# A change to a kernel

A Trainium2 kernel in raw Bass. Each change is traced through the code before it is run; then its result is given, and at the end why.

## The inputs

From the reference program:

~~~python
kernel_name = 'mk_conv_attn_hybrid_d2_conv_nchw512_r2_86bd14'
~~~

The reference program's inputs, by name, type and shape:

~~~text
x: float32 [4, 256, 32, 32]
L0_conv_norm_gamma: float32 [256]
L0_conv_norm_beta: float32 [256]
L0_conv_wq: float32 [256, 256]
L0_conv_bq: float32 [256]
L0_conv_wk: float32 [256, 256]
L0_conv_bk: float32 [256]
L0_conv_wv: float32 [256, 256]
L0_conv_bv: float32 [256]
L0_conv_wp: float32 [256, 256]
L0_conv_bp: float32 [256]
L1_attn_q_w: float32 [256, 256]
L1_attn_k_w: float32 [256, 256]
L1_attn_v_w: float32 [256, 256]
L1_attn_o_w: float32 [256, 256]
L1_attn_gate_w: float32 [512, 256]
L1_attn_up_w: float32 [512, 256]
L1_attn_down_w: float32 [256, 512]
L1_attn_norm1_w: float32 [256]
L1_attn_norm2_w: float32 [256]
L1_ffn_gate_w: float32 [8, 256]
L1_ffn_w1: float32 [8, 1024, 256]
L1_ffn_b1: float32 [8, 1024]
L1_ffn_w2: float32 [8, 256, 1024]
L1_ffn_b2: float32 [8, 256]
~~~

## The kernel

This version passes the check below. Parts that the changes do not touch are left out, as marked.

~~~python
from contextlib import ExitStack
import concourse.bass as bass
from concourse import mybir
F32 = mybir.dt.float32
F32R = mybir.dt.float32r
F16 = mybir.dt.float16
U32 = mybir.dt.uint32
ALU = mybir.AluOpType
ACT = mybir.ActivationFunctionType
AX = mybir.AxisListType
P = 128
B = 4
C = 256
T = 1024
CC = C // P
GROUP = 8
QB = T // P
# ... lines 18 to 21 left out
class Scope:
# ... lines 23 to 25 left out
    def sb(self, name, shape, dt=F32):
        return self.ctx.enter_context(self.nc.sbuf_tensor(f"{self.tag}_{name}", shape, dt))
    def ps(self, name, shape, dt=F32):
        return self.ctx.enter_context(self.nc.psum_tensor(f"{self.tag}_{name}", shape, dt))
    def sem(self, name):
        sem = self.ctx.enter_context(self.nc.semaphore(f"{self.tag}_{name}"))
# ... lines 32 to 39 left out
def make_constants(nc, ident, ident_h, group_mean):
    with ExitStack() as ctx:
        s = Scope(nc, ctx, "const")
        filled, selected = s.sem("filled"), s.sem("selected")
        with nc.Block() as block:
            @block.gpsimd
            def _(pool):
# ... lines 47 to 59 left out
                pool.tensor_copy(ident_h[:, :], ident[:, :]).then_inc(selected, 1)
                pool.wait_ge(selected, 4)
        s.clear()
def prepare_weights(nc, tag, units, ident, further=()):
    with ExitStack() as ctx:
# ... lines 65 to 67 left out
        turned = [s.ps(f"turned{i}", [P, 512]) for i in range(3)]
        loaded = [s.sem(f"loaded{i}") for i in range(3)]
        turned_full, unit_read, hi_done, lo_done = (s.sem(n) for n in ("turned_full", "unit_read", "hi_done", "lo_done"))
# ... lines 71 to 74 left out
        with nc.Block() as block:
            @block.sync
            def _(sp):
                for u, (w, _, _) in enumerate(units):
                    if u >= 3:
                        sp.wait_ge(unit_read, u - 2)
                    sp.dma_start(view(u), w.rearrange("(o p) i -> p o i", p=P)).then_inc(loaded[u % 3], 16)
                for dst, src, sem in further:
                    sp.dma_start(dst, src, allow_slow_non_contiguous=dst.shape[-1] < P).then_inc(sem, 16)
            @block.tensor
            def _(pe):
                for n, (u, k) in enumerate(strips):
# ... lines 87 to 89 left out
                    if n >= 3:
                        pe.wait_ge(lo_done, n - 2)
                    for o in range(w.shape[0] // P):
                        last = pe.transpose(turned[n % 3][:, o * P:(o + 1) * P], view(u)[:, o, k * P:(k + 1) * P], ident[:, :])
                    last.then_inc(turned_full, 1)
                    if k == w.shape[1] // P - 1:
                        pe.wait_ge(turned_full, n + 1)
                        pe.sem_inc(unit_read, 1)
            @block.scalar
            def _(act):
                for n, (u, k) in enumerate(strips):
                    w, hi, _ = units[u]
                    act.wait_ge(turned_full, n + 1)
                    act.activation(hi[:, k, :], turned[n % 3][:, 0:w.shape[0]], ACT.Copy).then_inc(hi_done, 1)
            @block.vector
            def _(dve):
                for n, (u, k) in enumerate(strips):
                    w, hi, lo = units[u]
                    dve.wait_ge(hi_done, n + 1)
                    dve.tensor_tensor(lo[:, k, :], turned[n % 3][:, 0:w.shape[0]], hi[:, k, :].bitcast(F32),
                                      ALU.subtract).then_inc(lo_done, 1)
                dve.wait_ge(lo_done, len(strips))
# ... lines 112 to 187 left out
def conv_attention(nc, xs, x1, scale, shift, norm, fills, ident, w, bias, bias_loaded):
# ... lines 189 to 191 left out
    with ExitStack() as ctx:
# ... lines 193 to 204 left out
        turned = s.ps("turned", [P, QB, P])
# ... lines 206 to 223 left out
        with nc.Block() as block:
            @block.sync
            def _(sp):
                for dst, src, sem in fills:
                    sp.dma_start(dst, src).then_inc(sem, 16)
                with sp.Fori(0, B) as b:
                    sp.wait_ge(unit_done, (b + 1) * UNITS)
                    sp.dma_start(x1[b].rearrange("(c p) t -> p c t", p=P), xs[:, b, :, :]).then_inc(stored, 16)
                sp.wait_ge(stored, 16 * B)
                for _, _, sem in fills:
                    sp.wait_ge(sem, 16)
            @block.tensor
            def _(pe):
# ... lines 237 to 267 left out
                def turn(b, i):
                    pe.wait_ge(probs_ready, b * QB + i + 1)
                    pe.wait_ge(pt_lo_done, b * QB + i)
                    for j in range(QB):
                        last = pe.transpose(turned[:, j, :], probs[i % 2][:, j * P:(j + 1) * P], ident[:, :])
                    last.then_inc(turned_full, 1)
# ... lines 274 to 310 left out
                pe.wait_ge(bias_loaded, 64)
# ... lines 312 to 321 left out
            def _(act):
# ... lines 323 to 328 left out
                def exps(b, i):
                    act.wait_ge(neg_done, b * QB + i + 1)
                    act.wait_ge(turned_full, b * QB + max(i - 1, 0))
                    act.activation(probs[i % 2][:, :], score[i % 2][:, :], ACT.Exp, bias=negmax[:, i:i + 1], scale=SCALE,
                                   accum_out=rowsum[:, i:i + 1]).then_inc(exp_done, 1)
                def pt(b, i):
                    act.wait_ge(turned_full, b * QB + i + 1)
                    act.wait_ge(av_done, b * NG)
                    act.activation(pt_hi[:, i // GQ, :, i % GQ * P:(i % GQ + 1) * P], turned[:, :, :], ACT.Copy).then_inc(pt_hi_done, 1)
# ... lines 338 to 363 left out
                act.wait_ge(bias_loaded, 64)
# ... lines 365 to 370 left out
            def _(dve):
# ... lines 372 to 391 left out
                def pt(b, i):
                    dve.wait_ge(pt_hi_done, b * QB + i + 1)
                    qs = slice(i % GQ * P, (i % GQ + 1) * P)
                    dve.tensor_tensor(pt_lo[:, i // GQ, :, qs], turned[:, :, :], pt_hi[:, i // GQ, :, qs].bitcast(F32), ALU.subtract).then_inc(pt_lo_done, 1)
# ... lines 396 to 439 left out
                dve.wait_ge(bias_loaded, 64)
# ... lines 441 to 447 left out
D = C
# ... lines 449 to 457 left out
def token_block(nc, x1, t2, ident, ident_h, weights, norm1_w, norm2_w):
# ... lines 459 to 467 left out
    with ExitStack() as ctx:
# ... lines 469 to 471 left out
        xin = [s.sb(f"xin{i}", [P, CC, 2 * P]) for i in range(2)]
# ... lines 473 to 483 left out
        n1, n2 = s.sb("n1", [P, D]), s.sb("n2", [P, D])
# ... lines 485 to 495 left out
        junk, junk_qk = s.sb("junk", [P, D]), s.sb("junk_qk", [P, D])
        squares = [probs[:, i, 2:4, :] for i in range(2)]
        bank = s.ps("bank", [P, 8, 512])
# ... lines 499 to 506 left out
        names = tuple(f"w{n}_loaded" for n in range(len(weights))) + (
                 "w_full", "w_hi", "w_lo", "half_inv", "half_attn", "half_hi", "half_lo", "consts", "xin0", "xin1", "norm_loaded", "x_full", "x_copied", "stats_done", "front_scal", "front_act", "late_scal", "late_act", "res_done", "u_done", "h_done",
                 "hsq_done", "h_full", "hT_hi", "hT_lo", "qkv_full", "qk_copied", "v_copied", "gsq_done", "fac_done",
# ... lines 510 to 512 left out
                 "ff_hi_done", "ff_lo_done", "down_full", "o_added", "t2_done", "t2_stored", "log_done", "alpha_done", "passed")
        S = {n: s.sem(n) for n in names}
# ... lines 515 to 517 left out
        def split_of(n):
            unit, k = strips[n]
            if unit < 3:
                return *(part[:, k, unit * D:(unit + 1) * D] for part in w["qkv"]), D
            return *(part[:, k, :] for part in w[("gate", "up", "down", "o")[unit - 3]]), weights[unit].shape[0]
# ... lines 523 to 528 left out
        with nc.Block() as block:
            @block.gpsimd
            def _(pool):
                pool.memset(ones[:, :], 1.0).then_inc(S["consts"], 1)
                pool.memset(mask[:, :], 1.0).then_inc(S["consts"], 1)
                for slot in range(2):
                    pool.memset(stack[:, slot, :, :, :, 3, :], 0.0).then_inc(S["consts"], 1)
                pool.wait_ge(S["consts"], 4)
                pool.affine_select(out=mask[:, :], in_=mask[:, :], compare_op=ALU.is_ge, fill=0.0, base=0,
                                   pattern=[[1, P]], channel_multiplier=-1).then_inc(S["consts"], 1)
                for slot in range(2):
                    pool.memset(stack[:, slot, 0, :, :, 3, 2:4], 1.0).then_inc(S["consts"], 1)
                    pool.memset(stack[:, slot, 1, :, :, 3, 0:2], 1.0).then_inc(S["consts"], 1)
                def second_high(b):
                    for pr in range(PAIRS):
                        pool.wait_ge(S["stack_hi"], b * 3 * PAIRS + (3 * pr + 1))
                        pool.sem_inc(S["passed"], 1)
# ... lines 546 to 548 left out
                with pool.Fori(1, B) as b:
                    second_high(b)
            CONSTS = 9
            @block.sync
            def _(sp):
                def load(b, pr):
                    if not isinstance(b, int) or b or pr > 1:
                        sp.wait_ge(S["x_full"], b * PAIRS + (pr - 1))
                    sp.dma_start(xin[pr % 2][:, :, :], x1[b].rearrange("(c p) (n q) -> n p c q", p=P, q=2 * P)[pr]).then_inc(S[f"xin{pr % 2}"], 16)
                def store(b):
                    for pr in range(PAIRS):
                        sp.wait_ge(S["t2_done"], b * PAIRS + (pr + 1))
                        sp.dma_start(t2.rearrange("(b n t p) d -> b n p t d", p=P, t=2, n=PAIRS)[b, pr],
                                     res[:, 2 * pr:2 * pr + 2, :]).then_inc(S["t2_stored"], 16)
                def load_weight(n):
                    sp.dma_start(staged[n], weights[n].rearrange("(o p) i -> p o i", p=P)).then_inc(S[f"w{n}_loaded"], 16)
# ... lines 565 to 570 left out
                for dst, src in ((n1, norm1_w), (n2, norm2_w)):
                    sp.dma_start(dst[:, :], src.rearrange("(a d) -> a d", a=1).to_broadcast((P, D))).then_inc(S["norm_loaded"], 16)
                for n in range(3, len(weights)):
                    load_weight(n)
                with sp.Fori(1, B) as b:
# ... lines 576 to 579 left out
                sp.wait_ge(S["t2_stored"], 16 * PAIRS * B)
            @block.tensor
            def _(pe):
                def x_turned(b, pr):
                    pe.wait_ge(S[f"xin{pr % 2}"], 16 * (b * (PAIRS // 2) + (pr // 2 + 1)))
# ... lines 585 to 588 left out
                    for t in range(2):
                        for c in range(CC):
                            last = pe.transpose(bank[:, 4 + pr % 2, (t * CC + c) * P:(t * CC + c + 1) * P],
                                                xin[pr % 2][:, c, t * P:(t + 1) * P], ident[:, :])
                    last.then_inc(S["x_full"], 1)
                def h_turned(b, pr):
# ... lines 595 to 603 left out
                    last.then_inc(S["h_full"], 1)
# ... lines 605 to 616 left out
                def stacks(b, pr):
                    for n in range(4 * pr, 4 * pr + 4):
# ... lines 619 to 630 left out
                        out = bank[:, stack_bank(n), :].bitcast(F16)
                        for hh in range(H):
                            last = pe.transpose(out[:, hh * P:(hh + 1) * P],
                                                stack[:, pr % 2, side, t % 2, hh, :, :], ident_h[:, :])
# ... lines 635 to 686 left out
                def output(b, pr, nb=None):
# ... lines 688 to 695 left out
                    for t in range(2):
                        toks = slice((2 * pr + t) * P, (2 * pr + t + 1) * P)
                        last = split_product(pe, bank[:, o_bank(pr), t * D:(t + 1) * D],
# ... lines 699 to 707 left out
                def gate(b, n):
# ... lines 709 to 712 left out
                    for i in range(2):
                        wh, wl = w[("gate", "up")[i]]
# ... lines 715 to 718 left out
                def down(b, pr, nb=None):
                    wh, wl = w["down"]
                    g = pr // 2
                    pe.wait_ge(S["ff_lo_done"], b * 2 * FC + (g + 1) * FC)
                    if g == 1:
                        pe.wait_ge(S["t2_done"], b * PAIRS + (pr - 1))
                        if nb is not None:
                            pe.wait_ge(S[("qT_done", "kT_done")[pr % 2]], nb * NT + 4)
                    else:
                        pe.wait_ge(S["h2T_lo"], (b + 1) * PAIRS)
                    for t in range(2):
                        own = slice((2 * pr + t) % 4 * P, ((2 * pr + t) % 4 + 1) * P)
                        last = split_product(pe, bank[:, 4 + pr % 2, t * D:(t + 1) * D],
                                             [(ff_hi[:, f, own], ff_lo[:, f, own], wh[:, f, :], wl[:, f, :]) for f in range(FC)])
                    last.then_inc(S["down_full"], 1)
# ... lines 734 to 760 left out
                def late(b, nb):
# ... lines 762 to 781 left out
                    down(b, 0)
                    qkv(nb, 6)
                    qkv(nb, 7)
                    down(b, 1)
# ... lines 786 to 791 left out
                    down(b, 2, nb)
                    stacks(nb, 2)
                    down(b, 3, nb)
                    stacks(nb, 3)
                def last_late(b):
# ... lines 797 to 807 left out
                    down(b, 0)
                    down(b, 1)
                    for n in range(5, 8):
                        gate(b, n)
                    down(b, 2)
                    down(b, 3)
                pe.wait_ge(S["consts"], CONSTS)
# ... lines 815 to 817 left out
                with pe.Fori(1, B - 1) as b:
# ... lines 819 to 823 left out
            def _(act):
# ... lines 825 to 839 left out
                def h_high(b, pr):
                    act.wait_ge(S["h_full"], b * PAIRS + (pr + 1))
# ... lines 842 to 916 left out
                def q_turned(b, pr):
                    for t in (2 * pr, 2 * pr + 1):
                        act.wait_ge(S["stack_full"], b * 2 * NT + 2 * t + 1)
                        act.activation(qkT[:, 0, :, t * P:(t + 1) * P],
                                       bank[:, stack_bank(2 * t), :].bitcast(F16).rearrange("p (h q) -> p h q", h=H), ACT.Copy).then_inc(S["qT_done"], 1)
# ... lines 922 to 931 left out
                def weight_high(n):
                    hi, _, rows = split_of(n)
                    act.wait_ge(S["w_full"], n + 1)
                    act.activation(hi, bank[:, n % 4, 0:rows], ACT.Copy).then_inc(S["w_hi"], 1)
# ... lines 936 to 1029 left out
                act.wait_ge(S["consts"], CONSTS)
# ... lines 1031 to 1033 left out
                with act.Fori(1, B - 1) as b:
# ... lines 1035 to 1039 left out
            def _(dve):
# ... lines 1041 to 1045 left out
                def statistics(b):
# ... lines 1047 to 1052 left out
                    dve.sem_inc(S["passed"], 1)
# ... lines 1054 to 1081 left out
                def v_copy(b, t):
                    dve.wait_ge(S["qkv_full"], b * 2 * NT + (2 * t + 2))
                    dve.tensor_copy(v[:, t, :], bank[:, 7, 0:D]).then_inc(S["v_copied"], 1)
# ... lines 1085 to 1135 left out
                def scale_qk(b, pr):
                    ts = slice(2 * pr, 2 * pr + 2)
                    dve.tensor_tensor(qk[:, ts, :, :].rearrange("p t s d -> p (t s) d"), qk[:, ts, :, :].rearrange("p t s d -> p (t s) d"),
                                      fac[:, ts, :].rearrange("p t s -> p (t s)").rearrange("p (n a) -> p n a", a=1).to_broadcast((P, 4, D)), ALU.mult).then_inc(S["scaled"], 1)
# ... lines 1140 to 1216 left out
                def mean_square(b, half):
                    dve.wait_ge(S["x2sq_done"], b * NT + (half + 1) * NT // 2)
                    ts = slice(half * NT // 2, (half + 1) * NT // 2)
                    dve.tensor_scalar(mean_sq[:, ts], hsq2[:, ts], 1.0 / D, F32_EPS, ALU.mult, ALU.add).then_inc(LS, 1)
# ... lines 1221 to 1246 left out
                def k_turned(b, n):
# ... lines 1248 to 1250 left out
                    dve.tensor_copy(qkT[:, 1, :, n // 2 * P:(n // 2 + 1) * P],
                                    bank[:, stack_bank(n), :].bitcast(F16).rearrange("p (h q) -> p h q", h=H)).then_inc(S["kT_done"], 1)
# ... lines 1253 to 1266 left out
                def weight_low(n):
                    hi, lo, rows = split_of(n)
                    dve.wait_ge(S["w_hi"], n + 1)
                    dve.tensor_tensor(lo, bank[:, n % 4, 0:rows], hi.bitcast(F32), ALU.subtract).then_inc(S["w_lo"], 1)
# ... lines 1271 to 1388 left out
                dve.wait_ge(S["consts"], CONSTS)
# ... lines 1390 to 1392 left out
                with dve.Fori(1, B - 1) as b:
                    attention(b, b + 1)
                    late(b, b + 1)
                attention(B - 1, None)
                last_late(B - 1)
                dve.wait_ge(S["t2_done"], B * PAIRS)
E_N = 8
HID = 1024
HC = HID // P
TILES = B * T // P
TOPK = 2
# ... lines 1404 to 1410 stand in the diff
AHEAD = 1
def route(nc, t2, rows, ident, gate_w, w1, w2, w1T, w2T, expert_of):
    PER = TILES // TURNS
    CH = 4
    BANKS = 8
    each = AHEAD * BANKS // TURNS
    own = {i * PER // each: [divmod(a * each + i, BANKS) for a in range(TURNS)] for i in range(each)}
    with ExitStack() as ctx:
        s = Scope(nc, ctx, "route")
        xrow = s.sb("xrow", [P, TILES, ROW], F16)
        tok = [s.sb(f"tok{i}", [P, PER, D]) for i in range(2)]
        natural = s.sb("natural", [P, CH, 4 * D])
        gT = s.sb("gT", [P, CC, E_N])
        xT = s.sb("xT", [P, 2, CC, P])
        stats, mv = s.sb("stats", [P, PER, 6]), s.sb("mv", [P, PER, 2])
        va, vb = s.sb("va", [P, PER]), s.sb("vb", [P, PER])
        top, idx = s.sb("top", [P, PER, 8]), s.sb("idx", [P, PER, 8], U32)
        logit = s.sb("logit", [P, PER, E_N])
        idxf = s.sb("idxf", [P, TILES, TOPK])
        oh = s.sb("oh", [P, TOPK, TILES, E_N])
        member = s.sb("member", [P, TILES, E_N])
        before = s.sb("before", [P, P])
        all_ones = s.sb("all_ones", [P, P])
        iota_e = s.sb("iota_e", [P, E_N])
        iota_t = s.sb("iota_t", [P, TILES // GT])
        iota_s = s.sb("iota_s", [1, GROUPS])
        within, total = s.sb("within", [P, TILES, E_N]), s.sb("total", [P, TILES, E_N])
        scan = s.sb("scan", [P, 2, TILES, E_N])
        cmp = s.sb("cmp", [P, E_N, TILES // GT])
        groups_e = s.sb("groups_e", [P, E_N])
# ... lines 1441 to 1447 stand in the diff
        pbank = s.ps("pbank", [P, 2, TILES * E_N])
        names = ("consts", "gate_loaded", "tok0", "tok1", "chunk0", "chunk1", "chunk2", "chunk3", "w_full", "w_hi", "w_lo",
                 "stats_done", "var_done", "root_done", "rstd_done", "x_done", "x_hi", "x_lo", "xT_full", "xT_copied",
                 "logit_full", "logit_copied", "top_done", "idx_done", "plan", "counted", "exp_done", "choice_kept", "weights_set",
                 "pos_done", "scattered0", "scattered1", "map_done")
        S = {n: s.sem(n) for n in names}
        w1_v = w1.rearrange("e (a o p) d -> e a p o d", a=2, p=P)
        w2_v = w2.rearrange("e (a p) h -> e a p h", p=P)
        t2_v = t2.rearrange("(a t p) d -> a p t d", p=P, t=PER)
        def wdest(e, n):
            c, half = n // 2, n % 2
            if c < 2:
                return tuple(w1T[:, e, part, half, c * 512:(c + 1) * 512] for part in range(2))
            return tuple(w2T[:, e, part, half * 4:(half + 1) * 4, (c - 2) * P:(c - 1) * P] for part in range(2))
# ... lines 1462 to 1464 left out
        with nc.Block() as block:
            @block.gpsimd
            def _(pool):
                def load(a):
                    pool.dma_start(tok[a % 2][:, :, :], t2_v[a]).then_inc(S[f"tok{a % 2}"], 16)
                load(0)
                load(1)
                pool.memset(before[:, :], 1.0).then_inc(S["consts"], 1)
                pool.memset(all_ones[:, :], 1.0).then_inc(S["consts"], 1)
                pool.iota(iota_e[:, :], pattern=[[1, E_N]], base=0, channel_multiplier=0, allow_small_or_imprecise_dtypes=True).then_inc(S["consts"], 1)
# ... lines 1475 to 1481 stand in the diff
                    pool.wait_ge(S["x_lo"], a - 1)
                    pool.wait_ge(S["xT_full"], (a - 1) * PER)
                    load(a)
                for k in range(TOPK):
                    pool.wait_ge(S["pos_done"], k + 1)
                    pool.wait_ge(S["weights_set"], 1)
                    for half in range(2):
                        ts = range(half * TILES // 2, (half + 1) * TILES // 2)
                        if k:
                            pool.wait_ge(S[f"scattered{half}"], k * len(ts) * 16)
                            own = slice(ts.start, ts.stop)
                            pool.tensor_copy(xrow[:, own, 2 * D + 2:2 * D + 4].bitcast(F32)[:, :, 0], wt[:, k, own]).then_inc(S["weights_set"], 1)
                            pool.wait_ge(S["weights_set"], 2 + half)
                        for t in ts:
                            pool.indirect_dma_start(rows, bass.IndirectOffsetOnAxis(ap=pos[:, k, t:t + 1], axis=0),
# ... lines 1497 to 1503 stand in the diff
                    src = w1_v[e, c] if c < 2 else w2_v[e, c - 2]
                    dst = natural[:, c, :].rearrange("p (o d) -> p o d", d=D) if c < 2 else natural[:, c, :]
                    sp.dma_start(dst, src).then_inc(S[f"chunk{c}"], 16)
                for k in range(CC):
                    sp.dma_start(gT[:, k, :], gate_w[:, k * P:(k + 1) * P].rearrange("e p -> p e"), allow_slow_non_contiguous=True).then_inc(S["gate_loaded"], 16)
                for c in range(CH):
                    chunk(0, c)
                with sp.Fori(0, E_N - 1) as e:
                    for c in range(CH):
                        sp.wait_ge(S["w_full"], e * BANKS + (2 * c + 2))
                        chunk(e + 1, c)
            @block.scalar
            def _(act):
# ... lines 1517 to 1523 left out
                for a in range(TURNS):
                    for i in range(PER):
# ... lines 1526 to 1528 left out
                        act.activation(xT[:, i % 2, :, :], xbank[i % 2][:, 0:CC * P].rearrange("p (c q) -> p c q", c=CC), ACT.Copy).then_inc(S["xT_copied"], 1)
                        if i == 0:
                            act.wait_ge(S["x_done"], (a + 1) * PER)
                            act.activation(xrow[:, a * PER:(a + 1) * PER, 0:D], tok[a % 2][:, :, :], ACT.Copy, scale=GAIN).then_inc(S["x_hi"], 1)
# ... lines 1533 to 1538 left out
                with act.Fori(AHEAD, E_N) as e:
# ... lines 1540 to 1542 left out
            def _(pe):
                def weight(e, n):
# ... lines 1545 to 1549 left out
                    for i in range(4):
                        src = natural[:, c, i * D + half * P:i * D + (half + 1) * P] if c < 2 else natural[:, c, (half * 4 + i) * P:(half * 4 + i + 1) * P]
                        last = pe.transpose(wbank[n % 4][:, i * P:(i + 1) * P], src, ident[:, :])
                    last.then_inc(S["w_full"], 1)
                def logits(a, i):
# ... lines 1555 to 1557 left out
                    for k in range(CC):
                        last = pe.matmul(lbank[:, i, :], xT[:, i % 2, k, :], gT[:, k, :], start=k == 0, stop=k == CC - 1)
                    last.then_inc(S["logit_full"], 1)
                pe.wait_ge(S["gate_loaded"], 16 * CC)
                for a in range(TURNS):
                    for i in range(PER):
# ... lines 1564 to 1566 left out
                        for k in range(CC):
                            last = pe.transpose(xbank[i % 2][:, k * P:(k + 1) * P], tok[a % 2][:, i, k * P:(k + 1) * P], ident[:, :])
# ... lines 1569 to 1574 left out
                pe.wait_ge(S["consts"], CONSTS)
# ... lines 1576 to 1579 left out
                with pe.Fori(AHEAD, E_N) as e:
# ... lines 1581 to 1583 left out
            def _(dve):
# ... lines 1585 to 1588 left out
                def variance(a):
                    dve.wait_ge(S[f"tok{a % 2}"], 16 * (a // 2 + 1))
                    for i in range(PER):
                        dve.bn_stats(stats[:, i, :], tok[a % 2][:, i, :]).then_inc(S["stats_done"], 1)
# ... lines 1593 to 1597 left out
                def normalise(a):
# ... lines 1599 to 1601 left out
                    for i in range(PER):
                        dve.tensor_scalar(tok[a % 2][:, i, :], tok[a % 2][:, i, :], mv[:, i, 0:1], va[:, i:i + 1], ALU.subtract, ALU.mult).then_inc(S["x_done"], 1)
                def low_parts(a):
                    dve.wait_ge(S["x_hi"], a + 1)
                    rs = slice(a * PER, (a + 1) * PER)
                    dve.scalar_tensor_tensor(xrow[:, rs, D:2 * D], tok[a % 2][:, :, :], GAIN, xrow[:, rs, 0:D], ALU.mult, ALU.subtract).then_inc(S["x_lo"], 1)
# ... lines 1608 to 1635 left out
                dve.wait_ge(S["consts"], CONSTS)
                for k in range(TOPK):
                    dve.tensor_tensor(oh[:, k, :, :], idxf[:, :, k:k + 1].to_broadcast((P, TILES, E_N)),
                                      iota_e[:, :].rearrange("p (a e) -> p a e", a=1).to_broadcast((P, TILES, E_N)), ALU.is_equal).then_inc(S["map_done"], 1)
# ... lines 1640 to 1647 left out
                wfield = xrow[:, :, 2 * D + 2:2 * D + 4].bitcast(F32)
                dve.tensor_copy(wfield[:, :, 0], wt[:, 0, :]).then_inc(S["weights_set"], 1)
                dve.wait_ge(S["counted"], 2)
                dve.tensor_copy(within[:, :, :], pbank[:, 0, :].rearrange("p (t e) -> p t e", e=E_N)).then_inc(plan, 1)
                dve.tensor_copy(total[:, :, :], pbank[:, 1, :].rearrange("p (t e) -> p t e", e=E_N)).then_inc(plan, 1)
                dve.wait_ge(plan, 8)
                dve.tensor_copy(scan[:, 0, :, :], total[:, :, :]).then_inc(plan, 1)
                n, step, at = 9, 1, 0
                while step < TILES:
                    dve.wait_ge(plan, n)
                    dve.tensor_copy(scan[:, 1 - at, 0:step, :], scan[:, at, 0:step, :]).then_inc(plan, 1)
                    dve.tensor_tensor(scan[:, 1 - at, step:TILES, :], scan[:, at, step:TILES, :], scan[:, at, 0:TILES - step, :], ALU.add).then_inc(plan, 1)
                    n, step, at = n + 2, step * 2, 1 - at
                dve.wait_ge(plan, n)
                dve.tensor_tensor(cmp[:, :, :], scan[:, at, TILES - 1, :].rearrange("p (e a) -> p e a", a=1).to_broadcast((P, E_N, TILES // GT)),
                                  iota_t[:, :].rearrange("p (a t) -> p a t", a=1).to_broadcast((P, E_N, TILES // GT)), ALU.is_gt).then_inc(plan, 1)
# ... lines 1664 to 1672 left out
                n, step, ea = n + 1, 1, 0
                while step < E_N:
                    dve.wait_ge(plan, n)
                    dve.tensor_copy(esc[:, 1 - ea, 0:step], esc[:, ea, 0:step]).then_inc(plan, 1)
                    dve.tensor_tensor(esc[:, 1 - ea, step:E_N], esc[:, ea, step:E_N], esc[:, ea, 0:E_N - step], ALU.add).then_inc(plan, 1)
                    n, step, ea = n + 2, step * 2, 1 - ea
                dve.wait_ge(plan, n)
                ends = esc[0:1, ea, 0:E_N - 1]
                dve.tensor_tensor(cmp_s[:, :, :], iota_s[:, :].rearrange("p (s a) -> p s a", a=1).to_broadcast((1, GROUPS, E_N - 1)),
                                  ends.rearrange("p (a e) -> p a e", a=1).to_broadcast((1, GROUPS, E_N - 1)), ALU.is_ge).then_inc(plan, 1)
# ... lines 1683 to 1685 left out
                dve.tensor_reduce(sum_s[:, :], cmp_s[:, :, :], AX.X, ALU.add).then_inc(plan, 1)
                dve.scalar_tensor_tensor(within[:, :, :], esc[:, 1 - ea, :].rearrange("p (a e) -> p a e", a=1).to_broadcast((P, TILES, E_N)), float(GS),
# ... lines 1688 to 1690 left out
                dve.tensor_copy(expert_of[:, :], sum_s[:, :]).then_inc(plan, 1)
                n += 1
                for k in range(TOPK):
                    dve.tensor_tensor(oh[:, k, :, :], oh[:, k, :, :], within[:, :, :], ALU.mult).then_inc(plan, 1)
                    n += 1
                    dve.wait_ge(plan, n)
                    dve.tensor_reduce(posf[:, :], oh[:, k, :, :], AX.X, ALU.add).then_inc(plan, 1)
                    n += 1
                    dve.wait_ge(plan, n)
                    dve.tensor_copy(pos[:, k, :], posf[:, :]).then_inc(S["pos_done"], 1)
                    dve.wait_ge(S["pos_done"], k + 1)
# ... lines 1702 to 1726 stand in the diff
            with eng.Fori(0, (GROUPS - 3) // 4) as i:
                for r in range(4):
                    step(i * 4 + (3 + r), (3 + r) % 4)
        assert (GROUPS - 3) % 4 == 0
        def early(j, n):
            return isinstance(j, int) and j < n
        with nc.Block() as block:
            @block.sync
            def _(sp):
                sp.dma_start(b1T[:, :, :], b1.rearrange("e (c p) -> p e c", p=P), allow_slow_non_contiguous=True).then_inc(S["bias_loaded"], 16)
# ... lines 1737 to 1745 stand in the diff
                def step(j, r):
                    pool.wait_ge(S["y_done"], j + 1)
                    if not early(j, 1):
                        pool.wait_ge(S["added"], j * (16 * GT))
                    pool.sem_inc(S["passed"], 1)
                    for t in range(GT):
                        pool.indirect_dma_start(acc, bass.IndirectOffsetOnAxis(ap=meta[r][:, t, 0:1].bitcast(U32), axis=0),
                                                y[r % 2][:, t, :], None, compute_op=ALU.add).then_inc(S["added"], 16)
                all_tiles(pool, step)
                pool.wait_ge(S["added"], GROUPS * 16 * GT)
            @block.tensor
# ... lines 1757 to 1783 stand in the diff
                            last.then_inc(S["h_full"], 1)
                def down(j, r):
                    q, e = r % 2, expert(j)
                    pe.wait_ge(S["lo_done"], j + 1)
                    if not early(j, 2):
                        pe.wait_ge(S["ysum_done"], j - 1)
                    for t in range(GT):
                        n = 0
                        for c in range(HC):
                            for hp, wp in ((0, 0), (0, 1), (1, 0)):
                                last = pe.matmul(ybank[q][:, t, :], (hid_hi, hid_lo)[hp][q][:, c, t * P:(t + 1) * P], w2T[:, e, wp, c, :],
                                                 start=n == 0, stop=n == 3 * HC - 1)
# ... lines 1796 to 1815 stand in the diff
                act.wait_ge(S["bias_loaded"], 32)
                def step(j, r):
                    q = r % 2
                    e = act.value_load(expert_of[0:1, bass.ds(j, 1)], min_val=0, max_val=E_N - 1)
                    if not early(j, 2):
                        act.wait_ge(S["lo_done"], j - 1)
                    for c in range(HC):
                        act.wait_ge(S["h_full"], j * (HC // 2) + (c // 2 + 1))
                        act.activation(hid[q][:, c, :], hbank[:, c, :], ACT.Gelu, bias=b1T[:, e, c:c + 1],
                                       scale=1.0 / (GAIN * GAIN)).then_inc(S["gelu_done"], 1)
                all_tiles(act, step)
# ... lines 1827 to 1839 stand in the diff
                    dve.tensor_scalar(hid_hi[q][:, :, :], hid[q][:, :, :], HID_GAIN, None, ALU.mult).then_inc(S["hi_done"], 1)
                    dve.wait_ge(S["hi_done"], j + 1)
                    dve.scalar_tensor_tensor(hid_lo[q][:, :, :], hid[q][:, :, :], HID_GAIN, hid_hi[q][:, :, :], ALU.mult, ALU.subtract).then_inc(S["lo_done"], 1)
                def out(j, r):
                    q = r % 2
                    e = dve.value_load(expert_of[0:1, bass.ds(j, 1)], min_val=0, max_val=E_N - 1)
                    dve.wait_ge(S["y_full"], j + 1)
                    dve.scalar_tensor_tensor(ysum[q][:, :, :], ybank[q][:, :, :], 1.0 / (GAIN * HID_GAIN),
                                             b2r[:, bass.ds(e, 1), :].to_broadcast((P, GT, D)), ALU.mult, ALU.add).then_inc(S["ysum_done"], 1)
# ... lines 1849 to 1872 stand in the diff
def write_out(nc, acc, out, ident):
    PER = T // P
    with ExitStack() as ctx:
        s = Scope(nc, ctx, "out")
        tok = [s.sb(f"tok{i}", [P, PER, D]) for i in range(B)]
        res = [s.sb(f"res{i}", [P, CC, T]) for i in range(2)]
        bank = [s.ps(f"bank{i}", [P, 512]) for i in range(4)]
        loaded = [s.sem(f"loaded{i}") for i in range(2 * B)]
        stored = [s.sem(f"stored{i}") for i in range(2)]
        full, copied, copied_act = (s.sem(n) for n in ("full", "copied", "copied_act"))
        src = acc[0:B * T, :].rearrange("(b t p) d -> b p t d", p=P, t=PER)
        UN = 2 * CC
        with nc.Block() as block:
            @block.sync
            def _(sp):
                for b in range(B):
                    for h in range(2):
                        ts = slice(h * PER // 2, (h + 1) * PER // 2)
                        sp.dma_start(tok[b][:, ts, :], src[b][:, ts, :]).then_inc(loaded[2 * b + h], 16)
            @block.tensor
            def _(pe):
                for b in range(B):
                    for n in range(UN):
# ... lines 1896 to 1899 left out
                        for i in range(4):
                            last = pe.transpose(bank[n][:, i * P:(i + 1) * P], tok[b][:, h * 4 + i, c * P:(c + 1) * P], ident[:, :])
# ... lines 1902 to 1925 left out
def make_blank_rows(nc, blank):
    with ExitStack() as ctx:
        s = Scope(nc, ctx, "fill")
        zeroed, numbered = s.sem("zeroed"), s.sem("numbered")
        with nc.Block() as block:
            @block.gpsimd
            def _(pool):
                pool.memset(blank[:, :, :], 0.0).then_inc(zeroed, 1)
                pool.wait_ge(zeroed, 1)
                pool.iota(blank[:, :, 2 * D:2 * D + 2].bitcast(U32), pattern=[[P, GT], [0, 1]], base=B * T, channel_multiplier=1).then_inc(numbered, 1)
                pool.wait_ge(numbered, 1)
        s.clear()
def build(nc, x, p, out):
    x1 = nc.dram_tensor("x1_scratch", (B, C, T), F32).ap()
    acc = nc.dram_tensor("acc_scratch", (B * T + GT * P, D), F32).ap()
    rows = nc.dram_tensor("rows_scratch", (GROUPS * GS, ROW // 2), U32).ap()
    with ExitStack() as whole:
        s = Scope(nc, whole, "all")
        ident, ident_h = s.sb("ident", [P, P]), s.sb("ident_h", [P, P], F16)
        with ExitStack() as ctx:
            s = Scope(nc, ctx, "l0")
            group_mean = s.sb("group_mean", [P, P])
            make_constants(nc, ident, ident_h, group_mean)
            blank = s.sb("blank", [P, GT, ROW], F16)
            make_blank_rows(nc, blank)
            filled = [s.sem(f"filled{t}") for t in range(GT)]
            fills = [(rows.rearrange("(n t p) r -> t p n r", p=P, t=GT)[t],
                      blank[:, t:t + 1, :].bitcast(U32).to_broadcast((P, GROUPS, ROW // 2)), filled[t]) for t in range(GT)]
# ... lines 1954 to 1959 left out
            bias, bias_loaded = s.sb("bias", [P, 4, CC]), s.sem("bias_loaded")
            loads[CC:CC] = [(bias[:, i, :], p[f"L0_conv_b{n}"].rearrange("(c p) -> p c", p=P), bias_loaded) for i, n in enumerate("qkvp")]
            norms = [GroupNorm(s, f"gn{i}", b0, b1, xs, x_loaded, gb, gb_loaded, group_mean, scale, shift) for i, (b0, b1) in enumerate(((0, 1), (1, B)))]
            prepare_weights(nc, "w0", [(p[f"L0_conv_w{n}"], *w[n]) for n in "qkvp"], ident, loads)
            first_group_norm(nc, norms[0])
            conv_attention(nc, xs, x1, scale, shift, norms[1], fills, ident, w, bias, bias_loaded)
            s.clear()
        token_block(nc, x1, acc[0:B * T, :], ident, ident_h, [p[f"L1_attn_{n}_w"] for n in ("q", "k", "v", "gate", "up", "down", "o")],
                    p["L1_attn_norm1_w"], p["L1_attn_norm2_w"])
        with ExitStack() as ctx:
            s = Scope(nc, ctx, "l2")
# ... lines 1971 to 1977 stand in the diff
    + [f"L1_ffn_{n}" for n in ("gate_w", "w1", "b1", "w2", "b2")]
def kernel(**inputs):
    import numpy as np
    from concourse import bacc
    from concourse.bass_utils import run_bass_kernel_spmd
    nc = bacc.Bacc("TRN2", target_bir_lowering=False, num_devices=1)
    arrays, args = {}, {}
    for name in _INS:
# ... lines 1986 to 1992 left out
~~~

## The check

Each version is built for the chip and then run in the instruction-level simulator with its race detector on. The run must end, and the outputs must be finite and agree with the reference within bounds. A version can fail by a data race, a semaphore race, a deadlock, NaN or inf, wrong values, a read of memory that it has not written, or a refusal by the build. The simulator fills memory that was never written with NaN and refuses most reads of bytes that still belong to an earlier tile.

## Change 1, to the kernel above

~~~diff
--- before.py
+++ after.py
@@ -1404,7 +1404,7 @@
 GT = 2
 GS = GT * P
 GROUPS = TILES * TOPK // GT + E_N - 1
-ROW = 2 * D + 4
+ROW = 2 * D + 16
 GAIN = 64.0
 HID_GAIN = 16.0
 TURNS = 4
@@ -1441,7 +1441,8 @@
         esc = s.sb("esc", [P, 2, E_N])
         posf, pos = s.sb("posf", [P, TILES]), s.sb("pos", [P, TOPK, TILES], U32)
         diff, wt = s.sb("diff", [P, TILES]), s.sb("wt", [P, TOPK, TILES])
-        cmp_s, sum_s = s.sb("cmp_s", [1, GROUPS, E_N - 1]), s.sb("sum_s", [1, GROUPS])
+        sum_s = s.sb("sum_s", [1, GROUPS])
+        cmp_s = tok[0][0:1, 0:2, :].rearrange("p a d -> p (a d)")[:, 0:GROUPS * (E_N - 1)].rearrange("p (s e) -> p s e", e=E_N - 1)
         wbank = [s.ps(f"wbank{i}", [P, 512]) for i in range(4)]
         xbank = [s.ps(f"xbank{i}", [P, 512]) for i in range(2)]
         lbank = s.ps("lbank", [P, PER, E_N])
@@ -1475,7 +1476,8 @@
                 pool.iota(iota_t[:, :], pattern=[[GS, TILES // GT]], base=0, channel_multiplier=0, allow_small_or_imprecise_dtypes=True).then_inc(S["consts"], 1)
                 pool.iota(iota_s[:, :], pattern=[[1, GROUPS]], base=0, channel_multiplier=0, allow_small_or_imprecise_dtypes=True).then_inc(S["consts"], 1)
                 pool.iota(xrow[:, :, 2 * D:2 * D + 2].bitcast(U32).rearrange("p t a -> p (t a)"), pattern=[[P, TILES]], base=0, channel_multiplier=1).then_inc(S["consts"], 1)
-                pool.wait_ge(S["consts"], 6)
+                pool.memset(xrow[:, :, 2 * D + 4:ROW], 0.0).then_inc(S["consts"], 1)
+                pool.wait_ge(S["consts"], 7)
                 pool.affine_select(out=before[:, :], in_=before[:, :], compare_op=ALU.is_gt, fill=0.0, base=0,
                                    pattern=[[1, P]], channel_multiplier=-1).then_inc(S["consts"], 1)
                 for a in range(2, TURNS):
@@ -1497,7 +1499,7 @@
                                                     xrow[:, t, :].bitcast(U32), None).then_inc(S[f"scattered{half}"], 16)
                 for half in range(2):
                     pool.wait_ge(S[f"scattered{half}"], TOPK * TILES // 2 * 16)
-            CONSTS = 7
+            CONSTS = 8
             @block.sync
             def _(sp):
                 def chunk(e, c):
@@ -1702,25 +1704,24 @@
                 with dve.Fori(AHEAD, E_N) as e:
                     for n in range(BANKS):
                         weight(e, n)
-def experts(nc, acc, rows, ident_h, b1, b2, w1T, w2T, expert_of):
+def experts(nc, acc, rows, b1, b2, w1T, w2T, expert_of):
     with ExitStack() as ctx:
         s = Scope(nc, ctx, "moe")
         b1T, b2r = s.sb("b1T", [P, E_N, HC]), s.sb("b2r", [P, E_N, D])
-        xin = [s.sb(f"xin{i}", [P, GT, ROW], F16) for i in range(2)]
         meta = [s.sb(f"meta{i}", [P, GT, 2]) for i in range(4)]
-        xT = [s.sb(f"xT{i}", [P, 2, CC, GS], F16) for i in range(2)]
+        xT = [s.sb(f"xT{i}", [P, 2 * CC, GS], F16) for i in range(2)]
         hid = [s.sb(f"hid{i}", [P, HC, GS]) for i in range(2)]
         hid_hi = [s.sb(f"hid_hi{i}", [P, HC, GS], F16) for i in range(2)]
         hid_lo = [s.sb(f"hid_lo{i}", [P, HC, GS], F16) for i in range(2)]
         y = [s.sb(f"y{i}", [P, GT, D]) for i in range(2)]
         ysum = [s.sb(f"ysum{i}", [P, GT, D]) for i in range(2)]
-        turned = s.ps("turned", [P, 2 * CC, GS], F16)
         hbank = s.ps("hbank", [P, HC, GS])
         ybank = [s.ps(f"ybank{i}", [P, GT, D]) for i in range(2)]
-        names = ("bias_loaded", "in0", "in1", "turned_full", "xT_done", "h_full", "gelu_done", "hi_done", "lo_done", "y_full",
-                 "meta_done", "ysum_done", "y_done", "added", "passed")
+        names = ("bias_loaded", "xT0", "xT1", "meta0", "meta1", "meta2", "meta3", "h_full", "gelu_done", "hi_done", "lo_done", "y_full",
+                 "ysum_done", "y_done", "added", "passed")
         S = {n: s.sem(n) for n in names}
-        rows_v = rows.rearrange("(n t p) r -> n p t r", p=P, t=GT)
+        meta_v = rows[:, D:D + 2].bitcast(F32).rearrange("(n t p) r -> n p t r", p=P, t=GT)
+        split_v = rows.bitcast(F16)[:, 0:2 * D].rearrange("(n q) d -> n q d", q=GS)
         def all_tiles(eng, step):
             for j in range(3):
                 step(j, j)
@@ -1737,9 +1738,11 @@
                 sp.dma_start(b2r[:, :, :], b2.rearrange("(a e) d -> a e d", a=1).to_broadcast((P, E_N, D))).then_inc(S["bias_loaded"], 16)
                 def step(j, r):
                     if not early(j, 2):
-                        sp.wait_ge(S["turned_full"], j - 1)
-                        sp.wait_ge(S["meta_done"], j - 1)
-                    sp.dma_start(xin[r % 2][:, :, :].bitcast(U32), rows_v[j]).then_inc(S[f"in{r % 2}"], 16)
+                        sp.wait_ge(S["h_full"], (j - 1) * (HC // 2))
+                    sp.dma_start_transpose(xT[r % 2][:, :, :], split_v[j]).then_inc(S[f"xT{r % 2}"], 16)
+                    if not early(j, 4):
+                        sp.wait_ge(S["added"], (j - 3) * (16 * GT))
+                    sp.dma_start(meta[r][:, :, :], meta_v[j]).then_inc(S[f"meta{r}"], 16)
                 all_tiles(sp, step)
             @block.gpsimd
             def _(pool):
@@ -1757,27 +1760,16 @@
             def _(pe):
                 def expert(j):
                     return pe.value_load(expert_of[0:1, bass.ds(j, 1)], min_val=0, max_val=E_N - 1)
-                def turn(j, r):
-                    q = r % 2
-                    pe.wait_ge(S[f"in{q}"], (j - q) * 8 + 16)
-                    if not early(j, 1):
-                        pe.wait_ge(S["xT_done"], j)
-                    for part in range(2):
-                        for k in range(CC):
-                            for t in range(GT):
-                                last = pe.transpose(turned[:, part * CC + k, t * P:(t + 1) * P],
-                                                    xin[q][:, t, part * D + k * P:part * D + (k + 1) * P], ident_h[:, :])
-                    last.then_inc(S["turned_full"], 1)
                 def up(j, r):
                     q, e = r % 2, expert(j)
-                    pe.wait_ge(S["xT_done"], j + 1)
+                    pe.wait_ge(S[f"xT{q}"], (j - q) * 8 + 16)
                     for c in range(HC):
                         if c % 2 == 0 and not early(j, 1):
                             pe.wait_ge(S["gelu_done"], j * HC - (HC - 2 - c))
                         n = 0
                         for wp, xp in ((0, 0), (0, 1), (1, 0)):
                             for k in range(CC):
-                                last = pe.matmul(hbank[:, c, :], w1T[:, e, wp, k, c * P:(c + 1) * P], xT[q][:, xp, k, :],
+                                last = pe.matmul(hbank[:, c, :], w1T[:, e, wp, k, c * P:(c + 1) * P], xT[q][:, xp * CC + k, :],
                                                  start=n == 0, stop=n == 5)
                                 n += 1
                         if c % 2 == 1:
@@ -1796,20 +1788,10 @@
                                 n += 1
                     last.then_inc(S["y_full"], 1)
                 def step(j, r):
-                    turn(j + 1, (r + 1) % 4)
                     up(j, r)
                     if not early(j, 1):
                         down(j - 1, (r - 1) % 4)
-                turn(0, 0)
-                for j in range(3):
-                    step(j, j)
-                with pe.Fori(0, (GROUPS - 3) // 4 - 1) as i:
-                    for r in range(4):
-                        step(i * 4 + (3 + r), (3 + r) % 4)
-                for j in range(GROUPS - 4, GROUPS - 1):
-                    step(j, j % 4)
-                up(GROUPS - 1, (GROUPS - 1) % 4)
-                down(GROUPS - 2, (GROUPS - 2) % 4)
+                all_tiles(pe, step)
                 down(GROUPS - 1, (GROUPS - 1) % 4)
             @block.scalar
             def _(act):
@@ -1827,13 +1809,6 @@
             @block.vector
             def _(dve):
                 dve.wait_ge(S["bias_loaded"], 32)
-                def tokens(j, r):
-                    q = r % 2
-                    dve.wait_ge(S["turned_full"], j + 1)
-                    dve.tensor_copy(xT[q][:, :, :, :], turned[:, :, :].rearrange("p (a c) q -> p a c q", a=2)).then_inc(S["xT_done"], 1)
-                    if not early(j, 4):
-                        dve.wait_ge(S["added"], (j - 3) * (16 * GT))
-                    dve.tensor_copy(meta[r][:, :, :], xin[q][:, :, 2 * D:2 * D + 4].bitcast(F32)).then_inc(S["meta_done"], 1)
                 def split(j, r):
                     q = r % 2
                     dve.wait_ge(S["gelu_done"], (j + 1) * HC)
@@ -1849,24 +1824,15 @@
                     dve.wait_ge(S["ysum_done"], j + 1)
                     if not early(j, 2):
                         dve.wait_ge(S["added"], (j - 1) * (16 * GT))
+                    dve.wait_ge(S[f"meta{r}"], (j - r) * 4 + 16)
                     for t in range(GT):
                         last = dve.tensor_scalar(y[q][:, t, :], ysum[q][:, t, :], meta[r][:, t, 1:2], None, ALU.mult)
                     last.then_inc(S["y_done"], 1)
                 def step(j, r):
-                    tokens(j + 1, (r + 1) % 4)
                     if not early(j, 2):
                         out(j - 2, (r - 2) % 4)
                     split(j, r)
-                tokens(0, 0)
-                for j in range(3):
-                    step(j, j)
-                with dve.Fori(0, (GROUPS - 3) // 4 - 1) as i:
-                    for r in range(4):
-                        step(i * 4 + (3 + r), (3 + r) % 4)
-                for j in range(GROUPS - 4, GROUPS - 1):
-                    step(j, j % 4)
-                out(GROUPS - 3, (GROUPS - 3) % 4)
-                split(GROUPS - 1, (GROUPS - 1) % 4)
+                all_tiles(dve, step)
                 out(GROUPS - 2, (GROUPS - 2) % 4)
                 out(GROUPS - 1, (GROUPS - 1) % 4)
                 dve.wait_ge(S["y_done"], GROUPS)
@@ -1971,7 +1937,7 @@
             w1T, w2T = s.sb("w1T", [P, E_N, 2, CC, HID], F16), s.sb("w2T", [P, E_N, 2, HC, D], F16)
             expert_of = s.sb("expert_of", [1, GROUPS], mybir.dt.int32)
             route(nc, acc[0:B * T, :], rows, ident, p["L1_ffn_gate_w"], p["L1_ffn_w1"], p["L1_ffn_w2"], w1T, w2T, expert_of)
-            experts(nc, acc, rows, ident_h, p["L1_ffn_b1"], p["L1_ffn_b2"], w1T, w2T, expert_of)
+            experts(nc, acc, rows, p["L1_ffn_b1"], p["L1_ffn_b2"], w1T, w2T, expert_of)
         write_out(nc, acc, out, ident)
 _INS = ["x"] + [f"L0_conv_{n}" for n in ("norm_gamma", "norm_beta", "wq", "bq", "wk", "bk", "wv", "bv", "wp", "bp")] \
     + [f"L1_attn_{n}" for n in ("q_w", "k_w", "v_w", "o_w", "gate_w", "up_w", "down_w", "norm1_w", "norm2_w")] \
~~~

### Trace

1. The hunks, in order.
 - `ROW` goes from 516 to 528 fp16, which touches `blank`, `xrow`, `rows` and `fills`.
 - `cmp_s` becomes a view of `tok[0]`.
 - A pool memset covers the new pad columns; the pool wait goes from 6 to 7 and `CONSTS` from 7 to 8.
 - `experts` loses `xin`, `turned` and `ident_h`; `xT` becomes `[P, 4, 256]`; semaphores `xT0/1` and `meta0..3` appear; views `meta_v` and `split_v` replace `rows_v`.
 - SP issues a transposing DMA into `xT` and a plain DMA into `meta`.
 - PE loses `turn` and runs `all_tiles`. DVE loses `tokens`, waits on `meta{r}` in `out`, and runs `all_tiles`. The call site drops `ident_h`.

2. Row layout. D = 256, so an xrow row is 528 fp16 = 1056 bytes = 264 uint32. `rows` has width `ROW // 2` = 264, and both the scatter and the fills bitcast to 264 words. The token number at fp16 512:514 is word 256, and the weight at 514:516 is word 257. `rows[:, D:D + 2]` takes words 256 and 257, so `meta[..., 0:1]` is the index and `meta[..., 1:2]` the weight. 1056 = 33 × 32, so each source row starts on a 32-byte step.

3. Are the pad bytes written before the scatter reads them? `pool.memset(xrow[:, :, 2 * D + 4:ROW], 0.0)` covers columns 516 to 527, disjoint from the iota at 512:514 and the weight copy at 514:516. The increments before the wait are two memsets, four iotas and this memset: seven. The affine_select gives the eighth, matching `CONSTS = 8`. Pool waits at 7 before any scatter, so the pad is complete. Padding rows come from `blank`, memset over its whole width.

4. `cmp_s` in `tok[0]`. TILES = 4·1024/128 = 32; GROUPS = 32·2/2 + 7 = 39; 39 × 7 = 273 elements, inside the 512 of `tok[0][0:1, 0:2, :]`. Slice and split give (1, 39, 7), the old shape. TURNS = 4, so `tok[0]` last holds turn 2 and turn 3 uses `tok[1]`.

5. Can anything still read `tok[0]` when the comparison writes it? ScalarE reads turn 2 in the activation that raises `x_hi`, and `low_parts(2)` waits for 3. PE transposes turn 2 before turn 3 and before the matmuls behind `counted`, and `dve.wait_ge(S["counted"], 2)` precedes the write. Matmuls finish in program order, as the Trainium skill states for TensorE. The last pool load into it, turn 2, is behind the `tok0` wait in `variance`. The DVE's own read in `low_parts` lies many waited plan steps earlier. No open reader remains.

6. Space. In `route`, xrow grows 32 × 24 = 768 bytes per partition and cmp_s gives back 1092. `blank` grows 48 bytes in a scope whose total cannot be formed. `experts` drops two xin buffers, about 4 KiB. PSUM loses a bank: hbank 8 KiB plus two 2 KiB ybanks is 12 KiB.

7. Is the transposing DMA legal and correctly shaped? It comes from SP, which is HWDGE, with a 2-byte dtype and an SBUF destination, and the 256 source rows are a multiple of 16; these meet the constraints in the Trainium skill's DMA page. `split_v[j]` is `[256, 512]`; the output is `[128, 4, 256]`. Source column d = (part·2 + k)·128 + p should land at block part·2 + k, partition p. PE reads `xT[q][:, xp * CC + k, :]`, the same numbering. The 32-byte destination alignment depends on the allocator: `expert_of` is 156 bytes and four metas add 64 bytes. The printed lines do not settle the allocator's padding. Whether the builder takes a three-dimensional output or a register-held source offset the Trainium skill does not say.

8. Two transpose streams in flight corrupt each other. All transposes here come from SP, one stream; pool's accumulating DMAs do not transpose, and no remote writes exist. The hazard does not apply.

9. xT slot reuse. At j the slot was last read by `up(j-2)`. PE raises `h_full` once per odd c, four per tile, so after `up(j-2)` it is 4(j-1), exactly `(j - 1) * (HC // 2)`. j = 2 waits 4; j = 3 waits 8; j = 38 waits 148. PE waits `(j - q) * 8 + 16`: j = 0 gives 16, j = 1 gives 16, j = 2 gives 32, j = 3 gives 32, j = 38 gives 320 (the 20th even tile). The next load on a semaphore is issued after PE has used the previous one, so increments cannot mix.

10. meta slot reuse. At j the slot held tile j-4, read by DVE in `out(j-4)` and by pool as an offset. SP waits `added` at 32(j-3), that is tile j-4 complete. Pool issues tile j-3 only after `added` reaches 32(j-3), so later tiles cannot stand in for missing increments. DVE's reads precede `y_done`, which pool awaits. j = 3 inside the loop waits for 0. DVE's `(j - r) * 4 + 16` gives 16 for j = 0..3, 32 for j = 4, and 160 for j = 38 (r = 2), the tenth load of meta2. Pool has no meta wait, but `y_done` follows DVE's wait, so its read is ordered.

11. Removed waits. `xT_done`, `turned_full` and `meta_done` go with their buffers. Did one protect something else? `hid_hi[q]` at `split(j)` must follow `down(j-2)`: `out(j-2)` precedes it in the DVE step and waits `y_full` at j-1. `hid` is held by ScalarE's `lo_done` wait, hbank by `gelu_done`, ybank by `ysum_done`. All remain.

12. Could the new order deadlock? SP at j waits for `added` of tile j-4, after issuing transpose j. That needs `down(j-4)` in PE step j-3 and `out(j-4)` in DVE step j-2, which require tiles up to j-3 only. PE `down(j-1)` needs `split(j-1)`, in DVE step j-1 behind `out(j-3)`, whose `down` ran in PE step j-2. Both engines do 3 + 9·4 = 39 steps. The tail: PE does `down(38)`; DVE's last step did `out(36)`, then `out(37)` and `out(38)`. Every tile occurs once and the cycle does not close.

13. Is the small meta DMA acceptable? Its last dimension is two contiguous fp32 words, 8 bytes, with 256 runs per load, far below the descriptor limit. It is slow, yet the last dimension has unit step, unlike the loads that carry `allow_slow_non_contiguous`.

14. Weighing. No race, deadlock, unwritten byte or wrong index followed from the printed lines. The riskiest new access is the transposing write into `xT[r % 2]`: its reuse is closed by `sp.wait_ge(S["h_full"], (j - 1) * (HC // 2))` and its read by `pe.wait_ge(S[f"xT{q}"], (j - q) * 8 + 16)`. What remains is a build refusal over shape, register offset or alignment, which nothing printed establishes. The forecast is a pass.

Verdict before the run: it passes the check (chance of passing: 76 in 100).

### Result

The version passed the check. It also gave the right result on a Trainium2 chip.

## Why change 1 passed

A near version read memory that it had not written, or went out of bounds:

~~~text
RuntimeError: Attempt to read data for sbuf tensor route_xrow (id: 108) accessed memory that's potentially conflicting with
  - block_stack (line 27, 
~~~

From that version to this one:

~~~diff
--- before.py
+++ after.py
@@ -1477,5 +1477,6 @@
                 pool.iota(iota_s[:, :], pattern=[[1, GROUPS]], base=0, channel_multiplier=0, allow_small_or_imprecise_dtypes=True).then_inc(S["consts"], 1)
                 pool.iota(xrow[:, :, 2 * D:2 * D + 2].bitcast(U32).rearrange("p t a -> p (t a)"), pattern=[[P, TILES]], base=0, channel_multiplier=1).then_inc(S["consts"], 1)
-                pool.wait_ge(S["consts"], 6)
+                pool.memset(xrow[:, :, 2 * D + 4:ROW], 0.0).then_inc(S["consts"], 1)
+                pool.wait_ge(S["consts"], 7)
                 pool.affine_select(out=before[:, :], in_=before[:, :], compare_op=ALU.is_gt, fill=0.0, base=0,
                                    pattern=[[1, P]], channel_multiplier=-1).then_inc(S["consts"], 1)
@@ -1499,5 +1500,5 @@
                 for half in range(2):
                     pool.wait_ge(S[f"scattered{half}"], TOPK * TILES // 2 * 16)
-            CONSTS = 7
+            CONSTS = 8
             @block.sync
             def _(sp):
~~~

Widening `ROW` from `2 * D + 4` (516) to `2 * D + 16` (528) adds fp16 columns 516 to 527 to every xrow row. The token data fill 0 to 511, the iota 512 to 513 and the weight 514 to 515, so the twelve new columns have no other writer among the printed lines. Yet each scatter reads the whole row, `xrow[:, t, :].bitcast(U32)`.

The line that holds is `pool.memset(xrow[:, :, 2 * D + 4:ROW], 0.0)`, whose increment is counted in `pool.wait_ge(S["consts"], 7)`: two memsets, four iotas and this memset. Pool meets that wait before any scatter. `CONSTS = 8` adds the affine_select's increment.

The near version differs only in lacking the memset and these two counts. Its message reports a read of `route_xrow` that may conflict with `block_stack`, a buffer of the earlier token block. The instruction is not named; the scatter reading the unwritten pad is likely. The deciding rule is the check's stated one: the simulator refuses most reads of bytes that still belong to an earlier tile.

On a chip the near version's stale pad would likely do no harm (not run): `split_v` reads columns 0 to 511 and `meta_v` words 256 and 257, so nothing printed uses the pad afterwards.

The trace in hindsight. The forecast was right. Step 3 decided it: it asked who writes the pad before the scatter reads it and closed with the memset and the seven increments, exactly the lines the near version lacks. 

The recount agrees, including 273 elements of `cmp_s`, 148 for `h_full`, 320 for `xT0`, 160 for `meta2` and 39 steps.

Step 5 leans on left-out lines for the matmuls behind `counted` and the plan steps after `low_parts`. The pass in the simulator and the right result on a chip settle the doubts of step 7: the three-dimensional output, the register-held source offset and the alignment of `xT` were accepted and gave right values.

To carry over. When a row is padded and later copied whole, find a writer for the pad columns and a wait that covers it before the first copy, and recount every constant on the semaphore it increments.
